# A change to a kernel

A Trainium2 kernel in Tile. Each change is traced through the code before it is run; then its result is given, and at the end why.

## The kernel

This version passes the check below. Parts that the changes do not touch are left out, as marked.

~~~python
from contextlib import ExitStack
import concourse.bass as bass
import concourse.tile as tile
from concourse import mybir
from concourse._compat import with_exitstack
from concourse.masks import make_identity
F32 = mybir.dt.float32
F16 = mybir.dt.float16
BF16 = mybir.dt.bfloat16
I32 = mybir.dt.int32
I16 = mybir.dt.int16
AF = mybir.ActivationFunctionType
ALU = mybir.AluOpType
AX = mybir.AxisListType
N = 625
D = 1024
# ... lines 17 to 20 left out
NE = 8
NS = 2
TP = 125
NT = N // TP
KD = D // 128
EP = 125
EC = E // EP
WD = 64
NW = 10
ND = NW * WD
SH = 313
PACK = 4096
ROUND = 1.5 * 2.0**23
SLACK = 384
BAND = [
    (max(0, (EP * c - SLACK) >> 11), min(NW - 1, (EP * c + EP - 1 + SLACK) >> 11))
    for c in range(EC)
]
QC = 32
NJ = 11
# ... lines 41 to 47 stand in the diff
FK = 96
NFK = 3
HK = H // 128
LN_EPS = 1e-5
T5_EPS = 1e-6
@with_exitstack
def dense_kernel(
    ctx: ExitStack,
    tc: tile.TileContext,
    x: bass.AP,
    src: bass.AP,
# ... lines 59 to 73 left out
    sW2: bass.AP,
    sb2: bass.AP,
    out: bass.AP,
):
    nc = tc.nc
    const = ctx.enter_context(tc.tile_pool(name="const", bufs=1))
    big = ctx.enter_context(tc.tile_pool(name="big", bufs=1))
    small = ctx.enter_context(tc.tile_pool(name="small", bufs=3))
    rows = ctx.enter_context(tc.tile_pool(name="rows", bufs=3))
    wts = ctx.enter_context(tc.tile_pool(name="wts", bufs=2))
    psum = ctx.enter_context(tc.tile_pool(name="psum", bufs=1, space=bass.MemoryType.PSUM))
    def ps_acc(name):
        return psum.tile([128, 512], F32, tag="acc", name=name, bufs=5)
    def ps_mm(name):
        return psum.tile([128, 512], F32, tag="mm", name=name, bufs=3)
    def bcast_rows(v, parts):
        return bass.AP(tensor=v.tensor, offset=v.offset, ap=[[0, parts], [1, v.shape[0]]])
    src_i = const.tile([EP, EC], I32, name="src_i")
    dst_i = const.tile([EP, EC], I32, name="dst_i")
    ety_i = const.tile([EP, EC], I32, name="ety_i")
    nc.sync.dma_start(src_i, src.rearrange("(p c) -> p c", p=EP))
    nc.scalar.dma_start(dst_i, dst.rearrange("(p c) -> p c", p=EP))
    nc.sync.dma_start(ety_i, edge_type.rearrange("(p c) -> p c", p=EP))
    xh = big.tile([TP, NT, D], F32, name="xh")
    for t in range(NT):
        nc.sync.dma_start(xh[:, t, :], x[t * TP : (t + 1) * TP, :])
# ... lines 100 to 108 left out
    b2x = const.tile([NS + NE, D], F32, name="b2x")
# ... lines 110 to 114 left out
    gbig = gnn.enter_context(tc.tile_pool(name="gbig", bufs=1))
    oneh = gnn.enter_context(tc.tile_pool(name="oneh", bufs=5))
    grow = gnn.enter_context(tc.tile_pool(name="grow", bufs=2))
# ... lines 118 to 121 left out
    wo_t = gbig.tile([FK, NFK, D], F32, name="wo_t")
# ... lines 123 to 125 left out
    experts = [(sW1[i], sW2[i]) for i in range(NS)] + [(W1[i], W2[i]) for i in range(NE)]
    loaded = {}
    def load_expert(i):
        w1 = wts.tile([128, KD, H], F32, tag="w1", name=f"w1_{i}")
        w2 = wts.tile([128, HK, D], F32, tag="w2", name=f"w2_{i}")
# ... lines 131 to 133 left out
    KEYS = R * N
    iota = const.tile([128, KEYS], F16, name="iota")
    nc.gpsimd.iota(iota, pattern=[[1, KEYS]], base=0, channel_multiplier=0,
# ... lines 137 to 140 left out
    nc.gpsimd.iota(lower, pattern=[[1, NE], [-1, NE]], base=0, channel_multiplier=0,
                   allow_small_or_imprecise_dtypes=True)
    nc.vector.tensor_scalar(lower, lower, 0.0, None, op0=ALU.is_gt)
# ... lines 144 to 146 left out
    nc.vector.scalar_tensor_tensor(key, ety_i, float(N), dst_i, op0=ALU.mult, op1=ALU.add)
    def rsqrt(v, scale, eps, name):
        c = small.tile([TP, 4], F32, tag="rsq", name=name)
        nc.vector.tensor_scalar(c[:, 0:1], v, scale, eps, op0=ALU.mult, op1=ALU.add)
        nc.scalar.activation(c[:, 1:2], c[:, 0:1], AF.Sqrt)
        nc.vector.reciprocal(c[:, 2:3], c[:, 1:2])
        nc.vector.scalar_tensor_tensor(c[:, 3:4], c[:, 2:3], c[:, 0:1], c[:, 2:3],
                                       op0=ALU.mult, op1=ALU.mult)
        nc.vector.tensor_scalar(c[:, 3:4], c[:, 3:4], -0.5, 1.5, op0=ALU.mult, op1=ALU.add)
# ... lines 156 to 158 left out
    def layernorm(row, h, name):
        st = small.tile([TP, 2, 6], F32, tag="st", name=name + "s")
        for s in range(2):
            nc.vector.bn_stats(st[:, s, :], row[:, s * 512 : (s + 1) * 512])
# ... lines 163 to 165 left out
        nc.vector.tensor_scalar(h, row, mv[:, 0:1], rstd, op0=ALU.subtract, op1=ALU.mult)
# ... lines 167 to 172 left out
    def norms(t):
        h = rows.tile([TP, D], F32, tag="h", name=f"h_{t}")
        layernorm(xh[:, t, :], h, f"ln1_{t}")
        hn = grow.tile([TP, D], F32, tag="hn", name=f"hn_{t}", bufs=1)
        ss = small.tile([TP, 1], F32, tag="ss", name=f"ss_{t}")
        nc.scalar.activation(hn, h, AF.Square, accum_out=ss)
        r2 = rsqrt(ss, 1.0 / D, T5_EPS, f"t5_{t}")
        nc.scalar.activation(hn, h, AF.Copy, scale=r2)
        nc.vector.tensor_add(xh[:, t, :], xh[:, t, :], h)
        hns[t] = hn
    nT = big.tile([128, KD, N], F32, tag="actT", name="nT")
    def to_columns(t, row, colT, scaled):
        for g in range(2):
            p = ps_mm(f"p_t{g}_{t}")
            pv = p[:, : 4 * TP].rearrange("p (k n) -> p k n", k=4)
            for k in range(4):
                at = (4 * g + k) * 128
                nc.tensor.transpose(pv[:, k, :], row[:, at : at + 128], ident[:TP, :TP])
            o = colT[:, 4 * g : 4 * g + 4, t * TP : (t + 1) * TP]
            if scaled:
                w = vT[:, 4 * g : 4 * g + 4][:, :, None].to_broadcast([128, 4, TP])
# ... lines 194 to 198 left out
    def count_pass(i, between):
        c0, cn = PASSES[i]
        accs = [ps_acc(f"cnt_{i}_{m}") for m in range(NM)]
        for c in range(EC):
            oh_s = oneh.tile([EP, NM * 128], F16, tag="oh_s", name=f"ohs_{i}_{c}")
            nc.vector.tensor_scalar(oh_s, iota[:EP, : NM * 128], srcf[:, c : c + 1], None,
                                    op0=ALU.is_equal)
            oh_k = oneh.tile([EP, 418], F16, tag="oh_k", name=f"ohk_{i}_{c}")
            nc.vector.tensor_scalar(oh_k[:, :cn], iota[:EP, c0 : c0 + cn], key[:, c : c + 1], None,
# ... lines 208 to 220 left out
    rows_of = [min(128, N - 128 * m) for m in range(NM)]
    def project():
        for m in range(NM):
            n = rows_of[m]
            for r in range(R):
                p = ps_mm(f"p_rel_{m}_{r}")
# ... lines 227 to 236 left out
    def aggregate(d, r):
        p = ps_mm(f"p_agg_{d}_{r}")
        at = r * N + d * TP
# ... lines 240 to 243 left out
        inv = small.tile([TP, 2], F32, tag="inv", name=f"inv_{d}_{r}")
        nc.vector.tensor_scalar(inv[:, 0:1], p[:TP, F : F + 1], 1.0, None, op0=ALU.max)
        nc.vector.reciprocal(inv[:, 1:2], inv[:, 0:1])
        nc.vector.scalar_tensor_tensor(agg[:, d, :], p[:TP, :F], inv[:, 1:2], agg[:, d, :],
                                       op0=ALU.mult, op1=ALU.add)
# ... lines 249 to 260 left out
    def output_proj(d):
# ... lines 262 to 267 left out
        for s in range(2):
            cols = slice(s * 512, (s + 1) * 512)
            p = ps_acc(f"p_y_{d}_{s}")
# ... lines 271 to 274 left out
            nc.vector.tensor_add(xh[:, d, cols], xh[:, d, cols], p[:TP, :])
        h2 = rows.tile([TP, D], F32, tag="h", name=f"h2_{d}")
        layernorm(xh[:, d, :], h2, f"ln2_{d}")
        h2s[d] = h2
    def between0(c):
        t, at = divmod(c, EC // NT)
# ... lines 281 to 292 left out
    h2T = big.tile([128, KD, N], F32, tag="actT", name="h2T")
# ... lines 294 to 309 left out
    hid = ctx.enter_context(tc.tile_pool(name="hid", bufs=2))
# ... lines 311 to 313 left out
    wT = const.tile([NS + NE, N], F32, name="wT")
    def route():
        full = [TP, NT, NE, NE]
        other = gates[:, :, None, :].to_broadcast(full)
        own = gates[:, :, :, None].to_broadcast(full)
        above = const.tile(full, F32, name="above")
        equal = const.tile(full, F32, name="equal")
        nc.vector.tensor_tensor(above, other, own, op=ALU.is_gt)
        nc.vector.tensor_tensor(equal, other, own, op=ALU.is_equal)
        nc.vector.tensor_mul(equal, equal, lower[:, None, :, :].to_broadcast(full))
        nc.vector.tensor_add(above, above, equal)
        sel = const.tile([TP, NT, NE], F32, name="sel")
        nc.vector.tensor_reduce(sel, above, axis=AX.X, op=ALU.add)
        nc.vector.tensor_scalar(sel, sel, 1.5, None, op0=ALU.is_lt)
        top = const.tile([TP, NT], F32, name="top")
        nc.vector.tensor_reduce(top, gates, axis=AX.X, op=ALU.max)
        ex = const.tile([TP, NT, NE], F32, name="ex")
        wide = [TP, NT, NE]
        nc.vector.tensor_sub(ex, gates, top[:, :, None].to_broadcast(wide))
# ... lines 333 to 335 left out
        nc.vector.tensor_reduce(tot, ex, axis=AX.X, op=ALU.add)
# ... lines 337 to 339 left out
        nc.vector.tensor_mul(w[:, :, NS:], ex, inv[:, :, None].to_broadcast(wide))
    def output_biases():
# ... lines 342 to 347 left out
        for d in range(NT):
            for s in range(2):
                cols = slice(s * 512, (s + 1) * 512)
                p = ps_acc(f"p_b2_{d}_{s}")
                nc.tensor.matmul(p[:TP, :], wT[:, d * TP : (d + 1) * TP], b2x[:, cols],
                                 start=True, stop=True)
                nc.vector.tensor_add(xh[:, d, cols], xh[:, d, cols], p[:TP, :])
    hTs = {}
    CUTS = ((0, 313), (313, N))
    def expert_in(i):
        w1, _ = loaded[i]
        hT = hid.tile([128, HK, N], F32, tag="hT", name=f"hT_{i}")
        for t in range(HK):
            b = KD + i * HK + t
            for a, z in CUTS:
                p = ps_mm(f"p_h_{i}_{t}_{a}")
# ... lines 364 to 366 left out
                nc.scalar.activation(hT[:, t, a:z], p[:, : z - a], AF.Gelu, bias=vT[:, b : b + 1])
        hTs[i] = hT
    def expert_out(i, store):
        _, w2 = loaded[i]
        for d in range(NT):
            for s in range(2):
                cols = slice(s * 512, (s + 1) * 512)
                p = ps_acc(f"p_o_{i}_{d}_{s}")
# ... lines 375 to 377 left out
                nc.vector.scalar_tensor_tensor(xh[:, d, cols], p[:TP, :], w[:, d, i : i + 1],
                                               xh[:, d, cols], op0=ALU.mult, op1=ALU.add)
                if store:
                    nc.gpsimd.dma_start(out[d * TP : (d + 1) * TP, cols], xh[:, d, cols])
# ... lines 382 to 392 left out
def sparse_kernel(
# ... lines 394 to 397 left out
    src: bass.AP,
# ... lines 399 to 413 left out
    sW2: bass.AP,
    sb2: bass.AP,
    out: bass.AP,
):
    nc = tc.nc
    def pool(stack, name, bufs=1, side="left", **kw):
        return stack.enter_context(tc.tile_pool(name=name, bufs=bufs, side=side,
                                                reuse_waits="tile", **kw))
    const = pool(ctx, "const")
    small = pool(ctx, "small", 3)
    psum = ctx.enter_context(tc.tile_pool(name="psum", bufs=1, space=bass.MemoryType.PSUM))
# ... lines 425 to 432 stand in the diff
        return psum.tile([128, 512], F32, tag="mm", name=name, bufs=3)
    def bcast_rows(v, parts):
        return bass.AP(tensor=v.tensor, offset=v.offset, ap=[[0, parts], [1, v.shape[0]]])
    gnn = ExitStack()
    gbig = pool(gnn, "gbig")
    gsum = pool(gnn, "gsum")
    rows = pool(gnn, "rows", NT)
    grow = pool(gnn, "grow", 2)
    cnts = ExitStack()
    cbig = pool(cnts, "cbig")
    crow = pool(cnts, "crow", 2)
    front = ExitStack()
    fbig = pool(front, "fbig", side="right")
# ... lines 446 to 449 left out
    for name, v, eng in (("ety", edge_type, nc.sync), ("dst", dst, nc.scalar), ("src", src, nc.sync)):
        ti = fbig.tile([EH, 2 * EP], I32, name=f"{name}_i")
# ... lines 452 to 454 left out
    vec = fbig.tile([NV, 128], F32, name="vec")
    lnw = fbig.tile([KD, 128], F32, name="lnw")
    nc.scalar.dma_start(lnw, ln_w.rearrange("(k p) -> k p", p=128))
    xh = gsum.tile([128, NT, D], F32, name="xh")
    wg = fbig.tile([128, KD, R + 1, F], F32, name="wg")
    def load_x(t, n):
        nc.sync.dma_start(xh[:, t : t + n, :], bass.AP(tensor=x.tensor, offset=x.offset + t * TP * D,
                                                       ap=[[D, 128], [TP * D, n], [1, D]]))
# ... lines 463 to 468 left out
    for r in PARTS:
        nc.sync.dma_start(xh[r, NT - 1, :], x[(NT - 1) * TP + r.start : (NT - 1) * TP + r.stop, :])
# ... lines 471 to 474 left out
    KEYS = R * ND
    iota = fbig.tile([128, 128], F16, name="iota")
    nc.gpsimd.iota(iota, pattern=[[1, 128]], base=0, channel_multiplier=0,
                   allow_small_or_imprecise_dtypes=True)
    iotk = fbig.tile([128, KEYS], F16, name="iotk")
    nc.gpsimd.iota(iotk, pattern=[[WD, NW], [ND, R], [1, WD]], base=0, channel_multiplier=0,
# ... lines 481 to 484 left out
        nc.gpsimd.memset(sixteenth[:, t : t + 1], 16.0 ** -t)
    mask = const.tile([TP, NT], I32, name="mask")
    for m in range(NT):
        nc.gpsimd.memset(mask[:, m : m + 1], 15 << 4 * m)
    lower = const.tile([TP, NE, NE], F32, name="lower")
    nc.gpsimd.iota(lower, pattern=[[1, NE], [-1, NE]], base=0, channel_multiplier=0,
                   allow_small_or_imprecise_dtypes=True)
    below = const.tile([TP, TP], F16, name="below")
    nc.gpsimd.iota(below, pattern=[[1, TP]], base=0, channel_multiplier=-1,
                   allow_small_or_imprecise_dtypes=True)
# ... lines 495 to 502 stand in the diff
    nc.gpsimd.memset(kt, 4096.0)
    for half in range(2):
        for i, (step, base) in enumerate(((1, NQ), (2, half), (2, 0))):
            nc.gpsimd.iota(kt[:, i, half * NH2 : (half + 1) * NH2], pattern=[[step, NH2]], base=base,
                           channel_multiplier=0, allow_small_or_imprecise_dtypes=True)
    nc.gpsimd.iota(kt[:, 0, 2 * NH2 :], pattern=[[1, NQ]], base=0, channel_multiplier=0,
                   allow_small_or_imprecise_dtypes=True)
    kq = const.tile([1, 4], F32, name="kq")
    nc.gpsimd.iota(kq, pattern=[[1, 4]], base=0, channel_multiplier=0, allow_small_or_imprecise_dtypes=True)
    nc.vector.memset(onec, 1.0)
# ... lines 513 to 532 left out
    bd = dram.tile([3, NS + NE, D], F32, name="bd")
    nc.gpsimd.dma_start(bd[:, :NS, :], bass.AP(tensor=sb2.tensor, offset=sb2.offset,
                                               ap=[[0, 3], [D, NS], [1, D]]))
    nc.gpsimd.dma_start(bd[:, NS:, :], bass.AP(tensor=b2.tensor, offset=b2.offset,
                                               ap=[[0, 3], [D, NE], [1, D]]))
    b23 = const.tile([3 * QC, D], BF16, name="b23")
    def bias_parts():
        b2x = io.tile([3 * QC, D], F32, tag="io", name="b2x")
# ... lines 541 to 543 left out
        b2h = rt.tile([3 * QC, D], BF16, name="b2h")
        for j in range(3):
            with tc.issue_after(named.ins):
# ... lines 547 to 553 left out
    wo_t = gbig.tile([128, 2, D], F32, name="wo_t")
# ... lines 555 to 559 left out
    SP_, KW_, VV_ = range(3)
    cols = fbig.tile([EP, 3, EC, 2], F16, name="cols")
    def edge_columns():
        rowf = fbig.tile([EH, 2, 2 * EP], F32, name="rowf")
        nc.vector.tensor_copy(rowf[:, 0], rows_i["src"])
        nc.vector.scalar_tensor_tensor(rowf[:, 1], rows_i["ety"], float(ND), rows_i["dst"],
                                       op0=ALU.mult, op1=ALU.add)
# ... lines 567 to 574 left out
        def pairs(v):
            return v.rearrange("p j c -> p c j")[:, :, :, None].to_broadcast(wide)
        with tc.issue_after(table.ins):
            nc.scalar.copy(column(cols[:, KW_]), pairs(pv[:, 1]))
        q = fbig.tile([EP, 3, 2, EH], F32, name="q")
        nc.vector.tensor_scalar(q[:, 0], pv[:, 0], -float(TP // 2), 1.0 / TP, op0=ALU.add, op1=ALU.mult)
        nc.vector.tensor_scalar(q[:, 1], q[:, 0], ROUND, -ROUND, op0=ALU.add, op1=ALU.add)
        nc.vector.scalar_tensor_tensor(q[:, 2], q[:, 1], -float(TP), pv[:, 0], op0=ALU.mult, op1=ALU.add)
        nc.scalar.copy(column(cols[:, SP_]), pairs(q[:, 2]))
        return nc.vector.tensor_scalar(column(cols[:, VV_].bitcast(I16)), pairs(q[:, 1]), 4096.0, 7168.0,
                                       op0=ALU.mult, op1=ALU.add)
    flagf = const.tile([1, 2], F32, name="flagf")
    deg = const.tile([TP, R * NT], F32, name="deg")
    def check():
        p = ps_mm("p_deg")
        nc.tensor.matmul(p[:1, : R * NT], onec[:TP], deg, start=True, stop=True)
        nc.vector.tensor_reduce(flagf[:, 0:1], p[:1, : R * NT], axis=AX.X, op=ALU.add)
        nc.vector.tensor_scalar(flagf[:, 0:1], flagf[:, 0:1], float(E), None, op0=ALU.not_equal)
    def rsqrt(v, eps, name, n=1):
        c = small.tile([TP, 4, NT], F32, tag="rsq", name=name)
# ... lines 595 to 601 stand in the diff
        nc.vector.scalar_tensor_tensor(c[2], c[1], -0.5, c[0], op0=ALU.mult, op1=ALU.mult)
        r = small.tile([TP, NT], F32, tag="rsqo", name=name + "o")[:, :n]
        nc.vector.scalar_tensor_tensor(r, c[2], 1.5, c[0], op0=ALU.add, op1=ALU.mult)
        return r
    def layernorm(row, h, name):
        st = small.tile([TP, 2, 6], F32, tag="st", name=name + "s")
        for s in range(2):
            nc.vector.bn_stats(st[:, s, :], row[:, s * 512 : (s + 1) * 512])
        mv = small.tile([TP, 2], F32, tag="mv", name=name + "m")
        nc.vector.bn_aggr(mv, st.rearrange("p a b -> p (a b)"))
        rstd = rsqrt(mv[:, 1:2], LN_EPS, name + "r")
        nc.vector.tensor_scalar(h, row, mv[:, 0:1], rstd, op0=ALU.subtract, op1=ALU.mult)
# ... lines 614 to 616 left out
        p = ps_mm("p_lnw")
        nc.tensor.transpose(p[:, :KD], lnw, ident[:KD, :KD])
        nc.scalar.copy(lT, p[:, :KD])
    def transpose_vec():
        p = ps_mm("p_vec")
        nc.tensor.transpose(p[:, :NV], vec, ident[:NV, :NV])
        nc.vector.tensor_copy(vT, p[:, :NV])
    hs = {}
    mv = const.tile([TP, NT, 2], F32, name="mv1")
    rstd = const.tile([TP, NT], F32, name="rstd")
    sc2 = const.tile([TP, 2, NT], F32, name="sc2")
# ... lines 628 to 634 stand in the diff
        last = nc.vector.tensor_scalar(neg, mv[:, t, 0:1], -1.0, None, op0=ALU.mult)
        h = rows.tile([TP, D], F32, tag="h", name=f"h_{t}")
# ... lines 637 to 643 stand in the diff
        n = b - a
        var = mv[:, a:b, 1]
        nc.vector.tensor_copy(rstd[:, a:b], rsqrt(var, LN_EPS, f"ln1_{a}", n))
        ms = small.tile([TP, NT], F32, tag="ms", name=f"ms_{a}")
        nc.vector.tensor_mul(ms[:, :n], var, rstd[:, a:b])
        nc.vector.tensor_mul(ms[:, :n], ms[:, :n], rstd[:, a:b])
        r = rsqrt(ms[:, :n], T5_EPS, f"t5_{a}", n)
        nc.vector.tensor_mul(sc2[:, 0, a:b], r, rstd[:, a:b])
        nc.vector.tensor_mul(sc2[:, 1, a:b], sc2[:, 0, a:b], sixteenth[:, a:b])
# ... lines 653 to 659 stand in the diff
            p = ps_mm(f"p_t{g}_{t}")
            pv = p[:, : 4 * TP].rearrange("p (k n) -> p k n", k=4)
            for k in range(4):
                at = (4 * g + k) * 128
                nc.tensor.transpose(pv[:, k, :], row[:, at : at + 128], ident[:TP, :TP])
            o = colT[:, 4 * g : 4 * g + 4, t * TP : (t + 1) * TP]
            if scaled and g:
                v = nc.vector.tensor_mul(o, pv, lT[:, 4:8][:, :, None].to_broadcast([128, 4, TP]))
            elif scaled:
                for k in range(4):
                    a = nc.scalar.activation(o[:, k, :], pv[:, k, :], AF.Copy, scale=lT[:, k : k + 1])
            else:
                nc.scalar.copy(o, pv)
        if scaled and t == 0:
            evicted.extend((a, v))
    CT = cbig.tile([TP, NT, KEYS], BF16, name="CT")
    def count_out(w, acc):
        xi = crow.tile([TP, R * WD], I32, tag="xi", name=f"xi_{w}")
        nc.scalar.activation(xi, acc[:TP, : R * WD], AF.Copy, scale=256.0)
        five = [TP, NT, R * WD]
        ct = crow.tile(five, I32, tag="ct", name=f"ct_{w}")
        nc.vector.tensor_tensor(ct, xi[:, None, :].to_broadcast(five),
                                mask[:, :, None].to_broadcast(five), op=ALU.bitwise_and)
# ... lines 683 to 687 left out
    for c in range(EC):
        if groups and len(groups[-1]) < GROUP and BAND[groups[-1][0]] == BAND[c]:
            groups[-1].append(c)
        else:
            groups.append([c])
    def count_windows(between):
        accs = {}
        for cs in groups:
            c0, g = cs[0], len(cs)
            lo, hi = BAND[c0]
            kn = (hi - lo + 1) * 128
            oh_s = oneh.tile([EP, GROUP, 128], F16, tag="oh_s", name=f"ohs_{c0}")
            oh_k = oneh.tile([EP, GROUP, 256], F16, tag="oh_k", name=f"ohk_{c0}")
            def both(what, n):
                return [EP, g, n // 2, 2], cols[:, what, c0 : c0 + g][:, :, None, :].to_broadcast([EP, g, n // 2, 2])
            def halves(v):
                return v.rearrange("p g (a b) -> p g a b", b=2)
            order = ExitStack()
# ... lines 706 to 712 stand in the diff
            nc.vector.tensor_tensor(os, row[:, None].to_broadcast(shape), key, op=ALU.is_equal)
            nc.vector.tensor_tensor(os, os, both(VV_, 128)[1], op=ALU.mult)
            shape, key = both(KW_, kn)
            row = iotk[:EP, lo * 128 : lo * 128 + kn].rearrange("p (a b) -> p a b", b=2)
            nc.vector.tensor_tensor(halves(oh_k[:, :g, :kn]), row[:, None].to_broadcast(shape), key,
                                    op=ALU.is_equal)
            order.close()
            for i, c in enumerate(cs):
                for w in range(lo, hi + 1):
                    first = c == 0 or BAND[c - 1][1] < w
                    last = c == EC - 1 or BAND[c + 1][0] > w
                    if first:
                        accs[w] = ps_acc(f"cnt_{w}")
                    nc.tensor.matmul(accs[w][:, : R * WD], oh_s[:, i, :],
                                     oh_k[:, i, (w - lo) * 128 : (w - lo + 1) * 128],
                                     start=first, stop=last)
                    if last:
# ... lines 730 to 736 left out
    def project(i):
        r, m = divmod(i, NT)
        r = (r - 1) % (R + 1)
        p = ps_acc(f"p_pr_{m}_{r}")
# ... lines 741 to 743 left out
        if r < R:
            rest = crow.tile([TP, F], F32, tag="rest", name=f"rest_{m}_{r}")
# ... lines 746 to 750 left out
        else:
            nc.vector.scalar_tensor_tensor(agg[:, m, :], p[:TP, :F], sc2[:, 0, m : m + 1], cb,
                                           op0=ALU.mult, op1=ALU.add)
    def aggregate(d, r):
        p = ps_mm(f"p_agg_{d}_{r}")
        at = r * ND + d * TP
# ... lines 757 to 761 left out
        inv = small.tile([TP, 2], F32, tag="inv", name=f"inv_{d}_{r}")
        nc.vector.tensor_scalar(inv[:, 0:1], p[:TP, F : F + 1], 1.0, None, op0=ALU.max)
        nc.vector.reciprocal(inv[:, 1:2], inv[:, 0:1])
        nc.vector.scalar_tensor_tensor(agg[:, d, :], p[:TP, :F], inv[:, 1:2], agg[:, d, :],
                                       op0=ALU.mult, op1=ALU.add)
# ... lines 767 to 790 left out
    def output_proj(d):
        eT = eTs[d]
        ps = [ps_acc(f"p_y_{d}_{s}") for s in range(2)]
# ... lines 794 to 797 left out
        for s in range(2):
            r = slice(s * QC, s * QC + FL)
            nc.tensor.matmul(ps[s][:TP, :], eT[r, 2, :], wo_r[r], start=False, stop=True)
        for s in range(2):
            at = slice(s * 512, (s + 1) * 512)
            nc.vector.tensor_add(xh[:TP, d, at], xh[:TP, d, at], ps[s][:TP, :])
        h2 = rows.tile([TP, D], F32, tag="h", name=f"h2_{d}")
        layernorm(xh[:TP, d, :], h2, f"ln2_{d}")
        h2s[d] = h2
        for g in PARTS:
# ... lines 808 to 815 stand in the diff
        after[c].append((f, args))
    for t, (c0, c1) in enumerate(((0, 3), (4, 9), (13, 19), (16, 22), (20, 26))):
        if t:
            at(c0, stats, t)
        at(c1, to_columns, t, None, nT, True)
    at(30, transpose_vec)
    at(6, scales, 0, 2)
    at(18, scales, 2, 4)
    at(21, scales, 4, NT)
    for i, c in enumerate((7, 15, 21, 24, 28, *range(34, 72, 8), *range(74, 114, 9))):
        at(c, project, i)
    for t in range(NT):
        at(40 + 16 * t, add_h, t)
    for d, cs in enumerate(((70, 117), (78, 121), (106, 128), (138, 146))):
        for r in range(R):
            at(cs[r], aggregate, d, r)
        at(cs[1], elu, d)
        at(cs[1] + 8, elu_columns, d)
# ... lines 834 to 847 left out
    for s in range(NT + 2):
        if s == 0:
# ... lines 850 to 854 left out
            rt = pool(sh_in, "rt", side="right")
# ... lines 856 to 860 left out
            h2T = shi.tile([128, KD, N], F32, name="h2T")
# ... lines 862 to 870 left out
    w2a = pool(ctx, "w2a").tile([128, NE, HK, D], F32, name="w2a")
    for e in range(NE):
        nc.sync.dma_start(w2a[:, e], W2[e].rearrange("(k p) d -> p k d", p=128))
    CUTS = ((0, 313), (313, N))
    gT = rt.tile([128, 2, TP], F32, name="gT")
    gates = const.tile([TP, NT, NE], F32, name="gates")
    def gate():
        p = ps_mm("p_gate")
        last = NT - 1
        for at in range(2):
            for k in range(KD // (3 * at + 1)):
                for i in range(4):
                    c, t = (2 * i + k, last) if at else (k, i)
# ... lines 884 to 894 left out
    wT = hid.tile([3 * QC, N], BF16, name="wT")
    sel = const.tile([TP, NT, NE], F16, name="sel")
    wide = [TP, NT, NE]
    def route():
        full = [TP, NT, NE, NE]
        other = gates[:, :, None, :].to_broadcast(full)
        own = gates[:, :, :, None].to_broadcast(full)
        nc.vector.tensor_scalar(lower, lower, 0.0, None, op0=ALU.is_gt)
        above = rt.tile(full, F32, name="above")
        equal = rt.tile(full, F32, name="equal")
        nc.vector.tensor_tensor(above, other, own, op=ALU.is_gt)
        nc.vector.tensor_tensor(equal, other, own, op=ALU.is_equal)
        nc.vector.tensor_mul(equal, equal, lower[:, None, :, :].to_broadcast(full))
        nc.vector.tensor_add(above, above, equal)
        cnt = const.tile(wide, F32, name="cnt")
        nc.vector.tensor_reduce(cnt, above, axis=AX.X, op=ALU.add)
        nc.vector.tensor_scalar(sel, cnt, 1.5, None, op0=ALU.is_lt)
        top = const.tile([TP, NT], F32, name="top")
        nc.vector.tensor_reduce(top, gates, axis=AX.X, op=ALU.max)
        ex = const.tile(wide, F32, name="ex")
        nc.vector.tensor_sub(ex, gates, top[:, :, None].to_broadcast(wide))
# ... lines 916 to 918 left out
        nc.vector.tensor_reduce(tot, ex, axis=AX.X, op=ALU.add)
        inv = const.tile([TP, NT], F32, name="tot_inv")
        nc.vector.reciprocal(inv, tot)
        nc.vector.memset(w[:, :, :NS], 1.0)
        nc.vector.tensor_mul(w[:, :, NS:], ex, inv[:, :, None].to_broadcast(wide))
    shT = hid.tile([128, NS, HK, N], F32, name="shT")
    def shared_in(i, t):
        b = KD + i * HK + t
        for a, z in CUTS:
            p = ps_acc(f"p_sh_{i}_{t}_{a}")
            for k in range(KD):
# ... lines 930 to 938 stand in the diff
        ones = const.tile([TP, TP], F16, name="ones")
        nc.vector.memset(ones, 1.0)
        p = ps_mm("p_rank")
        rank = p[:TP, : NT * NE].rearrange("p (t e) -> p t e", t=NT)
        shared_in(0, 0)
        nc.tensor.matmul(p[:TP, : NT * NE], below, sel.rearrange("p t e -> p (t e)"),
                         start=True, stop=False)
        for t in range(NT - 1):
            nc.tensor.matmul(rank[:, t + 1 :, :], ones,
                             sel[:, t][:, None, :].to_broadcast([TP, NT - 1 - t, NE]),
# ... lines 949 to 952 left out
        ti = const.tile([TP, 4, NE], I32, name="ti")
        nc.vector.tensor_scalar(ti[:, 3], q[:TP, :NE], float(QS - 1), None, op0=ALU.add)
# ... lines 955 to 962 left out
        whole, half = (sc[:, 0, i, NE:] for i in range(2))
        end_w, end_h, end_q = (sc[:, 3, i, NE:] for i in range(3))
        base_w, base_h, base_q = (sc[:, 3, i, NE - 1 : 2 * NE - 1] for i in range(3))
        sh = const.tile([TP, 2], I32, name="sh")
        nc.vector.tensor_scalar(sh[:, 0:1], end_h[:, NE - 1 :], 1.0, None, op0=ALU.add)
        nc.vector.tensor_scalar(sh[:, 1:2], sh[:, 0:1], 1, None, op0=ALU.arith_shift_right)
        taken = const.tile([TP, 2], F32, name="taken")
        nc.vector.tensor_copy(taken[:, 0:1], sh[:, 1:2])
        nc.vector.tensor_scalar(taken[:, 1:2], taken[:, 0:1], -128.0, float(NJ * 128), op0=ALU.mult, op1=ALU.add)
        own = const.tile([TP, 5, NE], F32, name="own")
        nc.vector.tensor_scalar(own[:, 0], whole, 128.0, None, op0=ALU.mult)
        nc.vector.scalar_tensor_tensor(own[:, 1], half, float(HS), own[:, 0], op0=ALU.mult, op1=ALU.add)
        nc.vector.scalar_tensor_tensor(own[:, 2], base_q, float(QS), own[:, 1], op0=ALU.mult, op1=ALU.subtract)
        nc.vector.tensor_scalar(own[:, 2], own[:, 2], float(NH2 * 128), None, op0=ALU.add)
        nc.vector.scalar_tensor_tensor(own[:, 3], base_h, float(HS), own[:, 0], op0=ALU.mult, op1=ALU.subtract)
        nc.vector.tensor_scalar(own[:, 4], base_w, 128.0, float(NM2 * 128), op0=ALU.mult, op1=ALU.add)
# ... lines 979 to 981 left out
        nc.vector.tensor_tensor(pos, rank, own[:, 2][:, None, :].to_broadcast(wide), op=ALU.add)
        for i in range(2):
            inside = const.tile(wide, F32, name=f"inside_{i}")
            nc.vector.tensor_tensor(inside, rank, own[:, 1 - i][:, None, :].to_broadcast(wide), op=ALU.is_lt)
            nc.vector.tensor_mul(inside, inside, own[:, 3 + i][:, None, :].to_broadcast(wide))
            nc.vector.tensor_add(pos, pos, inside)
        gone = const.tile(wide, F32, name="gone")
        nc.vector.scalar_tensor_tensor(gone, pos, float(NJ * 128), taken[:, 1:2, None].to_broadcast(wide),
                                       op0=ALU.is_ge, op1=ALU.mult)
        nc.vector.tensor_sub(pos, pos, gone)
        m = const.tile([TP, 2, NT, NE], F32, name="m")
        nc.vector.scalar_tensor_tensor(m[:, 0], pos, -4096.0, sel, op0=ALU.add, op1=ALU.mult)
        nc.vector.tensor_mul(m[:, 1], pos, sel)
        ab = const.tile([TP, 2, NT], F32, name="ab")
        nc.vector.tensor_reduce(ab[:, 0], m[:, 0], axis=AX.X, op=ALU.min)
        nc.vector.tensor_reduce(ab[:, 1], m[:, 1], axis=AX.X, op=ALU.max)
        both_ = [TP, 2, NT, NE]
        nc.vector.tensor_tensor(m, m, ab[:, :, :, None].to_broadcast(both_), op=ALU.is_equal)
        nc.vector.tensor_mul(m, m, w[:, None, :, NS:].to_broadcast(both_))
        nc.vector.tensor_reduce(wab, m, axis=AX.X, op=ALU.add)
# ... lines 1002 to 1012 stand in the diff
        pc = const.tile([TP, 2, 2, NT], F16, name="pc")
        nc.vector.tensor_copy(pc[:, 0], full)
        nc.vector.tensor_copy(pc[:, 1], col)
        oh = rt.tile([TP, 2, NT, 128], F16, name="oh")
        oj = const.tile([TP, 2, NT, NJ], F16, name="oj")
        q = ps_mm("p_tok")
        for a in range(2):
            nc.vector.tensor_tensor(oh[:, a], it[:, None, :].to_broadcast([TP, NT, 128]),
# ... lines 1021 to 1033 stand in the diff
        ge = const.tile([1, 2, nt, NE], F32, name="ge")
        es = const.tile([1, 2 * nt], F32, name="es")
        for i, end in enumerate((end_w, end_h)):
            nc.vector.tensor_tensor(ge[:, i], end[:1, None, :].to_broadcast([1, nt, NE]),
                                    kt[:, i][:, :, None].to_broadcast([1, nt, NE]), op=ALU.is_le)
        nc.vector.tensor_reduce(es.rearrange("o (a n) -> o a n", a=2), ge, axis=AX.X, op=ALU.add)
        nc.vector.tensor_tensor(kt[:, 2], kt[:, 2], end_h[:1, NE - 1 :].to_broadcast([1, nt]), op=ALU.is_lt)
        nc.vector.tensor_sub(es[:, nt:], es[:, nt:], es[:, :nt])
        nc.vector.tensor_mul(es[:, nt:], es[:, nt:], kt[:, 2])
        nc.vector.tensor_add(es[:, :nt], es[:, :nt], es[:, nt:])
        gq = const.tile([1, 4, NE], F32, name="gq")
        nc.vector.tensor_tensor(gq, end_q[:1, None, :].to_broadcast([1, 4, NE]),
                                kq[:, :, None].to_broadcast([1, 4, NE]), op=ALU.is_le)
        nc.vector.tensor_reduce(es[:, nt : nt + 4], gq, axis=AX.X, op=ALU.add)
        nc.vector.tensor_scalar(ej, es[:, : nt + 4], float(NE - 1), None, op0=ALU.min)
        over = const.tile([1, 3], F32, name="over")
        nc.vector.tensor_tensor(over[:, 0:1], end_w[:1, NE - 1 :], taken[:1, 0:1], op=ALU.add)
        nc.vector.tensor_scalar(over[:, 0:1], over[:, 0:1], NQ + NH2 + 0.5, None, op0=ALU.is_gt)
        nc.vector.tensor_scalar(over[:, 1:2], end_h[:1, NE - 1 :], 2 * NH2 + 0.5, None, op0=ALU.is_gt)
        nc.vector.tensor_scalar(over[:, 2:3], end_q[:1, NE - 1 :], 4.5, None, op0=ALU.is_gt)
        nc.vector.tensor_reduce(flagf[:, 1:2], over, axis=AX.X, op=ALU.add)
        nc.vector.tensor_tensor(flag, flagf[:, 0:1], flagf[:, 1:2], op=ALU.add)
        return named
    def weights_T():
        nc.vector.tensor_scalar(w[:, :, NS:], w[:, :, NS:], float(NS), None, op0=ALU.mult)
        NW_ = NS + NE
        part = rt.tile([TP, NT, 3 * QC], F32, name="part")
        nc.vector.memset(part, 0.0)
        near = const.tile([TP, NT, NW_], BF16, name="near")
        for i in range(3):
            nc.vector.tensor_copy(near, w)
            for j in range(3):
                at = j * QC + i * NW_
                nc.vector.tensor_copy(part[:, :, at : at + NW_], near)
            if i < 2:
                nc.vector.tensor_sub(w, w, near)
        for a, b in ((0, 3), (3, NT)):
            p = ps_mm(f"p_wT_{a}")
            for d in range(a, b):
                nc.tensor.transpose(p[: 3 * QC, (d - a) * TP : (d - a + 1) * TP], part[:, d, :],
# ... lines 1074 to 1077 left out
    named = slots()
# ... lines 1079 to 1084 left out
    hjT = mid.tile([128, NJ, HK, 128], F32, name="hjT")
    xts = ExitStack()
    xt = pool(xts, "xt", 2, side="right")
    _, e_of = nc.values_load_multi_w_load_instructions(
        ej, engines=[mybir.EngineType.PE, mybir.EngineType.Activation], min_val=0, max_val=NE - 1,
        skip_runtime_bounds_check_because="a count of eight ends at most, cut to seven")
    def parts(j):
        if j < NH2:
            return (0, HS, e_of[j]), (HS, 128, e_of[NH2 + j])
        if j < NM2:
            return [(QS * i, QS * (i + 1), e_of[nt + i]) for i in range(4)]
        return ((0, 128, e_of[NH2 + j - 1]),)
    xsT, p_hs, w1m = {}, {}, {}
    def fetch(j):
        xs = io.tile([128, D], F32, tag="io", name=f"xs_{j}")
        nc.gpsimd.indirect_dma_start(
            out=xs, out_offset=None, in_=h2d,
            in_offset=bass.IndirectOffsetOnAxis(ap=tok[:, j : j + 1], axis=0))
        t_ = xt.tile([128, KD, 128], F32, tag="xsT", name=f"xsT_{j}")
        for g in range(2):
            p = ps_acc(f"p_x{g}_{j}")
# ... lines 1106 to 1115 left out
        for jj, a, e in copies.get(j, ()):
            w1m[jj, a] = xt.tile([128, 1, KD, H], F32, tag="w1m", bufs=3, name=f"w1m_{jj}_{a}")
            with tc.issue_after(copied.ins):
# ... lines 1119 to 1131 left out
    def expert_mid(j):
# ... lines 1133 to 1135 left out
        for t in range(HK):
            for a, b, e in parts(j):
                nc.scalar.activation(hjT[:, j, t, a:b], p[:, t * 128 + a : t * 128 + b], AF.Gelu,
                                     bias=bT[:, bass.ds(e, 1), t])
    whole = range(NM2, NJ)
    tiles = (*whole[:3], 0, whole[3], 1, whole[4], 2, *whole[5:], NH2)
    copies = {}
    for i, (j, a, e) in zip((1, 3, 5, 6, 8, 9), ((j, a, e) for j in tiles for a, _, e in parts(j)[1:])):
        copies[tiles[i]] = [(j, a, e)]
    for s in range(NJ + 2):
        if s < NJ:
            fetch(tiles[s])
        if 0 <= s - 1 < NJ:
            expert_in(tiles[s - 1])
        if 0 <= s - 2 < NJ:
            expert_mid(tiles[s - 2])
    xts.close()
    in_w.close()
# ... lines 1154 to 1181 stand in the diff
            at = slice(s * 512, (s + 1) * 512)
            p = ps_acc(f"p_yj_{j}_{s}")
            for k in range(HK):
                for a, b, e in parts(j):
# ... lines 1186 to 1200 stand in the diff
        with ExitStack() as order:
            if added:
                order.enter_context(tc.issue_after(added[-1].ins))
# ... lines 1204 to 1210 stand in the diff
    banks = 0
    for d in range(NT):
        if d == LATE:
            for i in range(d, NT):
                add_experts(i)
        own = slice(d * TP, (d + 1) * TP)
        for at in ((0, 512), (512, D)) if d < NT - 1 else ((0, 512), (512, 768), (768, D)):
            n = at[1] - at[0]
            at = slice(*at)
            p = (ps_mm if banks % 8 > 4 else ps_acc)(f"p_o_{d}_{at.start}")
            banks += 1
            with tc.issue_after(made.ins):
                for i in range(NS):
                    for k in range(HK):
                        nc.tensor.matmul(p[:TP, :n], shT[:, i, k, own], sw2[:, i, k, at],
                                         start=(i == 0 and k == 0), stop=False)
                nc.tensor.matmul(p[:TP, :n], wT[:, own], b23[:, at], start=False, stop=True)
            add(x1[:, d, at], p[:TP, :n], 1.0 / NS, x1[:, d, at])
# ... lines 1229 to 1232 left out
        if d < NT - 1:
            store(d, slice(0, D))
def gnn_ffn_kernel(tc, *args):
    nc = tc.nc
    with tc.tile_pool(name="flags", bufs=1) as flags:
        flag = flags.tile([1, 1], I32, name="flag")
# ... lines 1239 to 1242 left out
_INS = [
    "x", "src", "dst", "edge_type_2", "L0_gnn_ln_weight", "L0_gnn_W_rel", "L0_gnn_W_root",
# ... lines 1245 to 1247 left out
_OUTS = [((N, D), "float32")]
def kernel(**inputs):
# ... lines 1250 to 1256 left out
    for name in _INS:
        a = _np.ascontiguousarray(inputs[name])
        arrays[f"in_{name}_dram"] = a
        args.append(nc.dram_tensor(f"in_{name}_dram", a.shape, _mybir.dt.from_np(a.dtype), kind="ExternalInput").ap())
    for i, (shape, dtype) in enumerate(_OUTS):
        dt = _mybir.dt.from_np(_np.dtype(dtype))
        args.append(nc.dram_tensor(f"out_{i}_dram", shape, dt, kind="ExternalOutput").ap())
# ... lines 1264 to 1267 left out
~~~

## The check

Each version is built for the chip and then run in the instruction-level simulator with its race detector on. The run must end, and the outputs must be finite and agree with the reference within bounds. A version can fail by a data race, a semaphore race, a deadlock, NaN or inf, wrong values, a read of memory that it has not written, or a refusal by the build. The simulator fills memory that was never written with NaN and refuses most reads of bytes that still belong to an earlier tile. Tile gives a tile its slot at its first write; tiles of one tag take their slots in the order in which the code first writes them, while other ready work may be reordered; a deadlock over slots is found when the kernel is built.

## Change 1, to the kernel above

~~~diff
--- before.py
+++ after.py
@@ -41,7 +41,7 @@
 NH2 = 3
 NM2 = NH2 + 1
 NQ = NJ - NM2
-NA = NM2 + 1
+YB = 1024
 HS = 64
 QS = 32
 NM = 5
@@ -425,8 +425,7 @@
     dram = ctx.enter_context(tc.tile_pool(name="dram", bufs=1, space=bass.MemoryType.DRAM))
     h2d = dram.tile([N, D], F32, name="h2d")
     x1d = dram.tile([N, D], F32, name="x1d")
-    ya = dram.tile([NA * 128, D], F32, name="ya")
-    yb = dram.tile([(NJ - NA) * 128, D], F32, name="yb")
+    yt = dram.tile([2 * YB, D], F32, name="yt")
     def ps_acc(name):
         return psum.tile([128, 512], F32, tag="acc", name=name, bufs=5)
     def ps_mm(name):
@@ -495,8 +494,8 @@
     it = const.tile([TP, 128], F16, name="it")
     nc.gpsimd.iota(it, pattern=[[1, 128]], base=0, channel_multiplier=0,
                    allow_small_or_imprecise_dtypes=True)
-    tid = const.tile([TP, NT], F16, name="tid")
-    nc.gpsimd.iota(tid, pattern=[[TP, NT]], base=0, channel_multiplier=1,
+    tid = const.tile([TP, 2, NT], F16, name="tid")
+    nc.gpsimd.iota(tid, pattern=[[YB, 2], [TP, NT]], base=1, channel_multiplier=1,
                    allow_small_or_imprecise_dtypes=True)
     nt = 2 * NH2 + NQ
     kt = const.tile([1, 3, nt], F32, name="kt")
@@ -595,7 +594,7 @@
         c = [c[:, i, :n] for i in range(4)]
         with ExitStack() as order:
             if n == 2:
-                order.enter_context(tc.issue_after(evicted[0].ins))
+                order.enter_context(tc.issue_after(second[1].ins))
             nc.scalar.activation(c[3], v, AF.Sqrt, bias=epsc[eps])
         nc.vector.reciprocal(c[0], c[3])
         nc.vector.scalar_tensor_tensor(c[1], v, eps, c[0], op0=ALU.add, op1=ALU.mult)
@@ -628,7 +627,7 @@
     def stats(t):
         st = small.tile([TP, 2, 6], F32, tag="st", name=f"st_{t}")
         for s in range(2):
-            with tc.issue_after((evicted[1] if t else behind).ins):
+            with tc.issue_after((second[0] if t > 1 else evicted[1] if t else behind).ins):
                 nc.vector.bn_stats(st[:, s, :], xh[:TP, t, s * 512 : (s + 1) * 512])
         nc.vector.bn_aggr(mv[:, t, :], st.rearrange("p a b -> p (a b)"))
         neg = small.tile([TP, 1], F32, tag="neg", name=f"neg_{t}")
@@ -637,7 +636,9 @@
         with ExitStack() as order:
             if t == 1:
                 order.enter_context(tc.issue_after(evicted[0].ins))
-            nc.scalar.activation(h, xh[:TP, t, :], AF.Identity, bias=neg)
+            moved = nc.scalar.activation(h, xh[:TP, t, :], AF.Identity, bias=neg)
+        if t == 1:
+            second.extend((last, moved))
         hs[t] = h
         return last
     def scales(a, b):
@@ -653,7 +654,7 @@
     def add_h(t):
         nc.vector.scalar_tensor_tensor(xh[:TP, t, :], hs[t], rstd[:, t : t + 1], xh[:TP, t, :],
                                        op0=ALU.mult, op1=ALU.add)
-    evicted = []
+    evicted, second = [], []
     nT = fbig.tile([128, KD, N], F32, name="nT")
     def to_columns(t, row, colT, scaled):
         for g in range(2):
@@ -706,7 +707,7 @@
             if c0 == 0:
                 order.enter_context(tc.issue_after(ahead.ins))
             elif c0 == 2 * GROUP:
-                order.enter_context(tc.issue_after(evicted[1].ins))
+                order.enter_context(tc.issue_after(second[0].ins))
             shape, key = both(SP_, 128)
             row = iota[:EP].rearrange("p (a b) -> p a b", b=2)
             os = halves(oh_s[:, :g, :])
@@ -808,8 +809,14 @@
             at = slice(d * TP + g.start, d * TP + g.stop)
             nc.gpsimd.dma_start(h2d[at, :], h2[g, :])
             nc.gpsimd.dma_start(x1d[at, :], xh[g, d, :])
+    def warm(n):
+        for _ in range(n):
+            nc.tensor.matmul(scrap[:, :128], iota, iota, start=True, stop=True)
+    scrap = ps_acc("scrap")
+    warm(24)
     behind = edge_columns()
     transpose_lnw()
+    warm(40)
     ahead = stats(0)
     after = {c: [] for c in range(EC)}
     def at(c, f, *args):
@@ -930,9 +937,9 @@
                 nc.tensor.matmul(p[:, : z - a], sw1[:, i, k, t * 128 : (t + 1) * 128],
                                  h2T[:, k, a:z], start=(k == 0), stop=(k == KD - 1))
             nc.scalar.activation(shT[:, i, t, a:z], p[:, : z - a], AF.Gelu, bias=vT[:, b : b + 1])
-    idx = const.tile([TP, 2, 2, NT], I32, name="idx")
     wab = const.tile([TP, 2, NT], F32, name="wab")
     tok = const.tile([128, NJ], I32, name="tok")
+    row = const.tile([128, NJ], I32, name="row")
     ej = const.tile([1, nt + 4], I32, name="ej")
     def slots():
         nc.vector.tensor_scalar(below, below, 0.0, None, op0=ALU.is_gt)
@@ -1002,11 +1009,6 @@
         nc.vector.tensor_scalar(ab[:, 0], ab[:, 0], 4096.0, None, op0=ALU.add)
         full = const.tile([TP, 2, NT], I32, name="full")
         nc.vector.tensor_copy(full, ab)
-        nc.vector.tensor_scalar(ab, ab, float(NJ * 128 - 1), None, op0=ALU.min)
-        low = const.tile([TP, 2, NT], F32, name="low")
-        nc.vector.tensor_scalar(low, ab, float(NA * 128), 4096.0, op0=ALU.is_lt, op1=ALU.mult)
-        nc.vector.scalar_tensor_tensor(idx[:, 1], ab, -float(NA * 128), low, op0=ALU.add, op1=ALU.add)
-        nc.vector.tensor_copy(idx[:, 0], ab)
         col = const.tile([TP, 2, NT], I32, name="col")
         nc.vector.tensor_scalar(col, full, 7, None, op0=ALU.arith_shift_right)
         nc.vector.tensor_scalar(full, full, 127, None, op0=ALU.bitwise_and)
@@ -1021,13 +1023,18 @@
                                     pc[:, 0, a][:, :, None].to_broadcast([TP, NT, 128]), op=ALU.is_equal)
             nc.vector.tensor_tensor(oj[:, a], it[:, None, :NJ].to_broadcast([TP, NT, NJ]),
                                     pc[:, 1, a][:, :, None].to_broadcast([TP, NT, NJ]), op=ALU.is_equal)
-            nc.vector.tensor_mul(oj[:, a], oj[:, a], tid[:, :, None].to_broadcast([TP, NT, NJ]))
+            nc.vector.tensor_mul(oj[:, a], oj[:, a], tid[:, a, :, None].to_broadcast([TP, NT, NJ]))
         shared_in(0, 1)
         for a in range(2):
             for t in range(NT):
                 nc.tensor.matmul(q[:, :NJ], oh[:, a, t], oj[:, a, t],
                                  start=(a == 0 and t == 0), stop=(a == 1 and t == NT - 1))
-        named = nc.vector.tensor_scalar(tok, q[:, :NJ], float(N - 1), None, op0=ALU.min)
+        t = rt.tile([128, 2, NJ], F32, name="t")
+        nc.vector.tensor_scalar(t[:, 0], q[:, :NJ], float(YB), float(YB), op0=ALU.is_ge, op1=ALU.mult)
+        nc.vector.scalar_tensor_tensor(t[:, 1], q[:, :NJ], -1.0, t[:, 0], op0=ALU.add, op1=ALU.subtract)
+        named = nc.vector.tensor_scalar(tok, t[:, 1], 0.0, float(N - 1), op0=ALU.max, op1=ALU.min)
+        nc.vector.tensor_scalar(t[:, 0], q[:, :NJ], 0.5, 4.0 * YB, op0=ALU.is_lt, op1=ALU.mult)
+        nc.vector.tensor_tensor(row, t[:, 0], q[:, :NJ], op=ALU.add)
         for at in (0, NH2):
             k = kt[:, 0, at : at + NH2]
             nc.vector.tensor_tensor(k, k, taken[:1, 0:1].to_broadcast([1, NH2]), op=ALU.subtract)
@@ -1154,28 +1161,19 @@
     late = pool(ctx, "late", side="right")
     sw2 = late.tile([128, NS, HK, D], F32, name="sw2")
     for i in range(NS):
-        nc.gpsimd.dma_start(sw2[:, i], sW2[i].rearrange("(k p) d -> p k d", p=128))
+        nc.sync.dma_start(sw2[:, i], sW2[i].rearrange("(k p) d -> p k d", p=128))
     x1 = late.tile([TP, NT, D], F32, name="x1")
     for t in range(NT):
-        nc.gpsimd.dma_start(x1[:, t, :], x1d[t * TP : (t + 1) * TP, :])
+        nc.sync.dma_start(x1[:, t, :], x1d[t * TP : (t + 1) * TP, :])
     gat = pool(ctx, "gat", 15, side="right")
-    gs = {}
-    def gather(part, src):
-        for d in range(NT):
-            for a in range(2):
-                if part == 0:
-                    gs[d, a] = gat.tile([128, D], F32, tag="y", name=f"g_{d}_{a}")[:TP]
-                nc.gpsimd.indirect_dma_start(
-                    out=gs[d, a], out_offset=None, in_=src,
-                    in_offset=bass.IndirectOffsetOnAxis(ap=idx[:, part, a, d : d + 1], axis=0),
-                    bounds_check=src.shape[0] - 1, oob_is_err=False)
-    ORDER = (*whole[:1], *range(NM2), *whole[1:])
+    ORDER = (*whole[:3], *range(NM2), *whole[3:])
     w2m = {}
     for j in ORDER:
         for a, _, e in parts(j)[1:]:
             for k in range(HK):
                 w2m[j, a, k] = gat.tile([128, D], F32, tag="y", name=f"w2m_{j}_{a}_{k}")
                 nc.scalar.copy(w2m[j, a, k][:, None, :], w2a[:, bass.ds(e, 1), k, :])
+    sent = []
     for n, j in enumerate(ORDER):
         y = gat.tile([128, D], F32, tag="y", name=f"ys_{j}")
         for s in range(2):
@@ -1186,15 +1184,21 @@
                     made = nc.tensor.matmul(p[a:b], hjT[:, j, k, a:b],
                                      w2m[j, a, k][:, at] if a else w2a[:, bass.ds(e, 1), k, at],
                                      start=(k == 0), stop=(k == HK - 1))
-            if s or n < NA - 1:
+            if s or n < 4:
                 nc.vector.tensor_copy(y[:, at], p)
             else:
                 nc.scalar.copy(y[:, at], p)
-        first = n < NA
-        nc.sync.dma_start((ya if first else yb)[(j - (0 if first else NA)) * 128 :][:128], y)
-        if n == NA - 1:
-            gather(0, ya)
-    gather(1, yb)
+        sent.append(nc.gpsimd.indirect_dma_start(
+            out=yt, out_offset=bass.IndirectOffsetOnAxis(ap=row[:, j : j + 1], axis=0), in_=y, in_offset=None,
+            bounds_check=2 * YB - 1, oob_is_err=False))
+        for s in sent[:-1]:
+            tc.declare_no_dep(sent[-1].ins, s.ins, reason="rows of different slots")
+    gs = {}
+    for d in range(NT):
+        for a in range(2):
+            at = a * YB + 1 + d * TP
+            gs[d, a] = gat.tile([128, D], F32, tag="y", name=f"g_{d}_{a}")
+            nc.sync.dma_start(gs[d, a], yt[at : at + 128, :])
     LATE = 2
     added = []
     def add(*args):
@@ -1204,7 +1208,7 @@
             added.append(nc.vector.scalar_tensor_tensor(*args, op0=ALU.mult, op1=ALU.add))
     def add_experts(d):
         for a in range(2):
-            add(x1[:, d, :], gs[d, a], wab[:, a, d : d + 1], x1[:, d, :])
+            add(x1[:, d, :], gs[d, a][:TP], wab[:, a, d : d + 1], x1[:, d, :])
     def store(d, at):
         for g, eng in zip(PARTS, (nc.sync, nc.scalar)):
             eng.dma_start(out[d * TP + g.start : d * TP + g.stop, at], x1[g, d, at])
~~~

### Trace

1. The hunks, in order.
 - Constants: `NA` goes, `YB = 1024` comes.
 - DRAM: `ya` and `yb` become `yt`, 2048 rows of D.
 - `tid` becomes `[TP, 2, NT]` F16, base 1, step YB over its second dimension.
 - Issue edges: `second` partly replaces `evicted` in `rsqrt`, `stats` and `count_windows`.
 - `warm(24)` and `warm(40)`: matmuls of `iota` into an "acc" bank, `scrap`.
 - `idx` goes; `row` `[128, NJ]` I32 comes.
 - In `slots`: the `idx` arithmetic goes; `t`, a new `tok` and `row` come.
 - Tail: `sw2` and `x1` loads move to sync. Slot outputs are scattered into `yt` by `row`, with dependencies between scatters removed. `gs` is read by plain 128-row DMAs, and `[:TP]` moves into `add_experts`.

2. Values of `tid`. Pattern `[[YB, 2], [TP, NT]]`, base 1, channel step 1 gives a*1024 + 125*t + p + 1. First: 1. Last of a=0: 500+124+1 = 625. Last of a=1: 1649. F16 holds integers to 2048 exactly. The product with a 0/1 `oj` is exact, and each occupied slot sums one nonzero term in fp32. Thus q is 0 for an empty slot, 1..625, or 1025..1649.

3. `tok`. For q=1: the `is_ge` term is 0, `t[:, 1]` is 0, token 0. For q=1649: 1649-1-1024 = 624. For q=0: -1, raised to 0 by `ALU.max`. All are legal rows of `h2d`.

4. `row`. The `is_lt 0.5` term gives 4096 for an empty slot, so row is 4096, above `bounds_check=2 * YB - 1`, with `oob_is_err=False`. Occupied slots give q itself. Each of these Vector instructions has at most one tensor in PSUM (`q`) and the other, `t`, in SBUF, which the Trainium skill's PSUM page allows. Rewriting `t[:, 0]` after `t[:, 1]` and before `row` is an ordinary tracked hazard on one tile. `t` hides the loop variable only after its last loop use.

5. Do the removed clamps matter? `ab` is no longer cut to NJ*128-1, but its printed remaining uses are `full`, built before the cut in the old code too, and `col`. `idx` has no remaining printed reader. This closes.

6. Warm matmuls. `iota` is `[128, 128]` F16, filled by gpsimd before use. `scrap[:, :128]` is fp32, 512 bytes of one bank, every one with `start=True`. Nothing reads `scrap`, so no value can leak. Its "acc" slot is released after the 64th matmul, which depends only on `iota`. The later tiles of that tag can proceed, since the first four have other slots and the fifth waits only for that release.

7. Issue edges. Is `second` filled before use? `stats(1)` is placed at c=4 and fills it; `scales(0, 2)` is at 6 and `stats(2)` at 13, both later. The use at `c0 == 2 * GROUP` needs c=4 to have run; the value of GROUP and the call of the placed work are in left-out lines, so no finding rests there. Engines agree: `second[0]` is a Vector instruction ahead of Vector work, `second[1]` a Scalar one ahead of the Scalar `Sqrt`. `stats(1)` needs `xh` and `evicted`, neither of which needs the third group or `scales`, so the printed edges form no cycle.

8. Slots of tag "y", 15. `w2m` has three pairs for j = 0, 1, 2 and three parts for j = 3, six times HK tiles; H is left out, and with HK=2 that makes 12. Then `ys_4`, `ys_5`, `ys_6` take 12 to 14, and `ys_0` needs a release. Could `ys_0` be stuck, since `w2m_0` is used by s=1 too? `ys_4` is released when its scatter completes, which needs only `row` and `y`, so a slot returns. With ORDER = 4,5,6,0,1,2,3,7.. the three first tiles need no `w2m`. After the ys tiles, ten `gs` tiles fit once ys slots are released by scatters. No cycle appears.

9. Scatter against scatter. `tc.declare_no_dep(sent[-1].ins, s.ins, ...)` leaves eleven DMAs into `yt` unordered. The DMA page of the Trainium skill says nothing orders DMAs and that a repeated destination is unsafe. Are rows distinct? Each token has one slot per a, and q values differ across slots, so occupied rows are disjoint; empty ones are dropped. The bytes do not overlap. Whether the detector takes the actual rows or the whole tensor is not shown. The suspicion stays possible only.

10. Scatter against read. `nc.sync.dma_start(gs[d, a], yt[at : at + 128, :])` comes after all scatters. Only scatter pairs have their dependency removed; each read overlaps the declared destination of every scatter, so Tile should order it behind them. Whether a removed pair also hides an earlier writer is builder behaviour, so no verdict rests on it.

11. Rows that the reads cover. at = a*1024 + 1 + 125*d, 128 rows.
 - d=0, a=0: rows 1..128, all written as tokens 0..127.
 - d=3: 376..503, all within 1..625.
 - d=4: 501..628. Written rows end at 625, so 626, 627 and 628 have no writer.
 - d=4, a=1: 1525..1652; written rows end at 1649, so 1650..1652 have none.
 `yt` is a new name, so no unchanged left-out line can fill it. The scatters are its only writers, and 4096 is dropped rather than aimed at a pad row. The three rows are inside the 2048, so no bound is exceeded, but they were never written.

12. Do these rows reach the output? They land in partitions 125..127 of `gs[4, a]`. `add_experts` reads `gs[d, a][:TP]`, so the arithmetic stays finite. The old gather wrote only `[:TP]` and read only rows that `ys` stores had filled, so this exposure is new. The DMA itself does read never-written DRAM on every run, twice, whatever the schedule, and the check lists a read of unwritten memory as a failure.

13. The moved loads. `sw2` and `x1` on sync are plain, dtype-equal copies, legal there. `x1d` is written by gpsimd DMAs and is a Tile DRAM tile, so the read waits. `x1[:, t, :]` takes 125 rows. This closes.

14. Weighing. The index arithmetic, banks and slots hold. The reads of rows 626..628 and 1650..1652 of `yt` are certain on every schedule; the unordered scatters are only possible trouble. The values in question are discarded, so the version survives if a plain copy of filler bytes is tolerated. The forecast is a failure by a read of memory never written, at the d=4 load of `gs`, with real doubt.

Verdict before the run: it reads memory that it has not written, or goes out of bounds (chance of passing: 42 in 100).

### Result

The version produced NaN or inf.

~~~text
NonfiniteError: yt_72 has 3072 nan elements, 2.34375%
~~~

## Trying a fix

Step 11 found it: 3072 elements are three rows of D = 1024, and 2.34375% is 3 of 128 rows. For `d` = 4 that fits 626..628 or 1650..1652 of `yt`; the message does not name which. Only that last load must stop at TP rows.

~~~diff
--- before.py
+++ after.py
@@ -1199,5 +1199,6 @@
             at = a * YB + 1 + d * TP
             gs[d, a] = gat.tile([128, D], F32, tag="y", name=f"g_{d}_{a}")
-            nc.sync.dma_start(gs[d, a], yt[at : at + 128, :])
+            n = 128 if d < NT - 1 else TP
+            nc.sync.dma_start(gs[d, a][:n], yt[at : at + n, :])
     LATE = 2
     added = []
~~~

The last loads now end at rows 625 and 1649, the last rows that the scatters fill; for smaller `d` the 128 rows stay inside the written range. `add_experts` reads only `[:TP]`, so the unfilled partitions stay unread. No slot or byte is added. The remaining risk is a race report over the scatters freed by `tc.declare_no_dep`, or over reads behind them, which the first message could have hidden. That is the smaller chance. Chance of passing: 85 in 100.

The patched version passed the check.

The run confirms that stopping the two d = 4 loads at TP rows suffices, and the feared race report did not come; the patched version was not run on a chip. The patch cures the fault without added order, giving up the 128-row shape in two of ten loads. Untested is an overflow: a position that is still NJ * 128 or more after `gone` is subtracted matches no column of `oj`, so its row of `yt` would lack a writer. The `over` terms feed `flag` for counts that are too large, but the lines that act on `flag` are left out.

## Why change 1 failed

A plain DMA reads all that its access pattern names, so each row must have a writer, even where a later slice drops it. The rule comes from the check's statement about unwritten memory. Before the change the gathers filled only `[:TP]`, from rows that the `ys` stores had written. By the code a chip would copy stale bytes that `[:TP]` drops (not run on a chip).

The trace in hindsight. Step 11 decided it, and its counts hold. Step 12 rightly kept the rows out of the output; step 14's doubt whether a plain copy of filler is tolerated is settled, since the run reported NaN in `yt`.

Step 5 is false in "its printed remaining uses are `full`, built before the cut in the old code too, and `col`": `col` is computed from `full`, and `tensor_copy(full, ab)` is the changed code's only printed read of `ab` after the 4096 add. Its conclusion stands.

Step 7 rightly left the use at `2 * GROUP` open, as GROUP is not printed; step 8 rested on a guessed HK = 2. Step 9 puts the DMA page too broadly in "nothing orders DMAs": a wait on the completion semaphore orders them, and in one queue of one engine a later write comes after an earlier read. Its argument from disjoint rows does not need that sentence. The unordered scatters stay in the patched version, whose run raised no race.

To carry over. When the rows that a load names or the writers of its buffer change, compare every row that the load reads with the rows that some writer fills, the last block's end row above all, even where the extra partitions are later sliced off.
